# Fused quantised cross-attention and top-2 expert FFN kernel in raw Bass: semaphore hand-offs for the router softmax, the output-bank recycling and the final store

A Trainium2 kernel in raw Bass, reviewed for correctness before it was run.

## The reference

~~~python
import numpy as np
import jax
import jax.numpy as jnp
def _softmax(x, axis=-1):
    return jax.nn.softmax(x, axis=axis)
def _gelu(x):
    return jax.nn.gelu(x, approximate=True)
def _silu(x):
    return jax.nn.silu(x)
def _sigmoid(x):
    return jax.nn.sigmoid(x)
def _layernorm(x, axis=-1, eps=1e-05):
    m = jnp.mean(x, axis=axis, keepdims=True)
    v = jnp.var(x, axis=axis, keepdims=True)
    return (x - m) / jnp.sqrt(v + eps)
def _scatter_add(tgt, idx, src, axis=0):
    return tgt.at[idx].add(src)
def _segment_sum(src, seg, n):
    return jax.ops.segment_sum(src, seg, n)
kernel_name = 'mk_xattn_ffn_d1_seqx_r4_90013c'
def setup_inputs(seed: int=0):
    np.random.seed(seed)
    _w = jnp.asarray
    def _rec_inputs():
        import jax
        import jax.numpy as jnp
        _rk = jax.random.key(seed)
        x = -0.000125 + 0.9999 * jax.random.normal(jax.random.fold_in(_rk, 1), (4, 512, 512), jnp.float32)
        _lenS = 512 - jax.random.randint(jax.random.fold_in(_rk, 7), (4,), 0, max(1, 512 // 4) + 1, jnp.int32)
        _lenS2 = 512 - jax.random.randint(jax.random.fold_in(_rk, 8), (4,), 0, max(1, 512 // 4) + 1, jnp.int32)
        fside_BxS2xS2_0 = -3.05549e-07 + 0.0199987 * jax.random.normal(jax.random.fold_in(_rk, 11), (4, 512, 512), jnp.float32)
        _ctx_1024P = jax.random.normal(jax.random.fold_in(_rk, 12), (4, 16, 256), jnp.float32)
        _ctx_1024c = jax.random.dirichlet(jax.random.fold_in(_rk, 512), 0.3 * jnp.ones((16,), jnp.float32), (4, 512))
        _ctx_1024t = jnp.einsum('bsk,bkd->bsd', _ctx_1024c, _ctx_1024P)
        _ctx_1024t = _ctx_1024t * jax.lax.rsqrt(jnp.mean(jnp.square(_ctx_1024t)) + 1e-12) * 0.953939
        ctx_1024 = 6.82029e-06 + 0.0200006 * (_ctx_1024t + 0.3 * jax.random.normal(jax.random.fold_in(_rk, 612), (4, 512, 256), jnp.float32))
        return (x, fside_BxS2xS2_0, ctx_1024)
    x, fside_BxS2xS2_0, ctx_1024 = _rec_inputs()
    def _L0_xattn_setup():
        import jax, jax.numpy as jnp
        import numpy as np
        EPS = 1e-06
        QMAX = 127.0
        def _smooth_quant_linear(x, w):
            amax_x = jnp.max(jnp.abs(x), axis=0)
            amax_w = jnp.max(jnp.abs(w), axis=0)
            s = jnp.sqrt(jnp.maximum(amax_x, EPS) / jnp.maximum(amax_w, EPS))
            s = jnp.maximum(s, EPS)
            xs = x / s
            ws = w * s
            x_scale = jnp.maximum(jnp.max(jnp.abs(xs), axis=-1, keepdims=True), EPS) / QMAX
            w_scale = jnp.maximum(jnp.max(jnp.abs(ws), axis=-1, keepdims=True), EPS) / QMAX
            x_q = jnp.clip(jnp.round(xs / x_scale), -QMAX, QMAX)
            w_q = jnp.clip(jnp.round(ws / w_scale), -QMAX, QMAX)
            return x_q @ w_q.T * x_scale * w_scale.T
        def _expert_forward(xe, guw, dw):
            h = _smooth_quant_linear(xe, guw)
            gate, up = jnp.split(h, 2, axis=-1)
            a = jax.nn.silu(gate) * up
            return _smooth_quant_linear(a, dw)
        key = jax.random.key(seed)
        k1, k2, k3 = jax.random.split(key, 3)
        E, T, D, I = (8, 512, 512, 256)
        x = jax.random.normal(k1, (E, T, D), dtype=jnp.float32)
        gate_up_weight = jax.random.normal(k2, (E, 2 * I, D), dtype=jnp.float32) * 0.02
        down_weight = jax.random.normal(k3, (E, D, I), dtype=jnp.float32) * 0.02
        return {'x': x, 'gate_up_weight': gate_up_weight, 'down_weight': down_weight}
    _L0_xattn_all = _L0_xattn_setup()
    _L0_xattn_in = {k: v for k, v in _L0_xattn_all.items() if k in ()}
    del _L0_xattn_all
    def _L0_ffn_setup():
        import jax, jax.numpy as jnp
        import numpy as np
        B, S, D = (2, 1024, 512)
        E, DFF = (8, 2048)
        TOP_K = 2
        key = jax.random.key(seed)
        ks = jax.random.split(key, 4)
        scale_in = 1.0 / np.sqrt(D)
        scale_ff = 1.0 / np.sqrt(DFF)
        return {'hidden_states': jax.random.normal(ks[0], (B, S, D), dtype=jnp.float32), 'gate_w': jax.random.normal(ks[1], (E, D), dtype=jnp.float32) * scale_in, 'w1': jax.random.normal(ks[2], (E, D, DFF), dtype=jnp.float32) * scale_in, 'b1': jnp.zeros((E, DFF), dtype=jnp.float32), 'w2': jax.random.normal(ks[3], (E, DFF, D), dtype=jnp.float32) * scale_ff, 'b2': jnp.zeros((E, D), dtype=jnp.float32)}
    _L0_ffn_all = _L0_ffn_setup()
    _L0_ffn_in = {k: v for k, v in _L0_ffn_all.items() if k in ('gate_w', 'w1', 'b1', 'w2', 'b2')}
    del _L0_ffn_all
    return {'x': x, 'fside_BxS2xS2_0': fside_BxS2xS2_0, 'ctx_1024': ctx_1024, 'L0_ffn_gate_w': _L0_ffn_in['gate_w'], 'L0_ffn_w1': _L0_ffn_in['w1'], 'L0_ffn_b1': _L0_ffn_in['b1'], 'L0_ffn_w2': _L0_ffn_in['w2'], 'L0_ffn_b2': _L0_ffn_in['b2']}
def reference(x, fside_BxS2xS2_0, ctx_1024, L0_ffn_gate_w, L0_ffn_w1, L0_ffn_b1, L0_ffn_w2, L0_ffn_b2):
    import jax
    import jax.numpy as jnp
    def _L0_xattn_ref(x, gate_up_weight, down_weight):
        import jax, jax.numpy as jnp
        import numpy as np
        EPS = 1e-06
        QMAX = 127.0
        def _smooth_quant_linear(x, w):
            amax_x = jnp.max(jnp.abs(x), axis=0)
            amax_w = jnp.max(jnp.abs(w), axis=0)
            s = jnp.sqrt(jnp.maximum(amax_x, EPS) / jnp.maximum(amax_w, EPS))
            s = jnp.maximum(s, EPS)
            xs = x / s
            ws = w * s
            x_scale = jnp.maximum(jnp.max(jnp.abs(xs), axis=-1, keepdims=True), EPS) / QMAX
            w_scale = jnp.maximum(jnp.max(jnp.abs(ws), axis=-1, keepdims=True), EPS) / QMAX
            x_q = jnp.clip(jnp.round(xs / x_scale), -QMAX, QMAX)
            w_q = jnp.clip(jnp.round(ws / w_scale), -QMAX, QMAX)
            return x_q @ w_q.T * x_scale * w_scale.T
        def _expert_forward(xe, guw, dw):
            h = _smooth_quant_linear(xe, guw)
            gate, up = jnp.split(h, 2, axis=-1)
            a = jax.nn.silu(gate) * up
            return _smooth_quant_linear(a, dw)
        return jax.vmap(_expert_forward)(x, gate_up_weight, down_weight)
    def _L0_ffn_ref(hidden_states, gate_w, w1, b1, w2, b2):
        import jax, jax.numpy as jnp
        import numpy as np
        B, S, D = (2, 1024, 512)
        E, DFF = (8, 2048)
        TOP_K = 2
        b, s, d = hidden_states.shape
        x = hidden_states.reshape(-1, d)
        router_logits = x @ gate_w.T
        _, sel = jax.lax.top_k(router_logits.sum(axis=0), TOP_K)
        rw = jax.nn.softmax(router_logits[:, sel].astype(jnp.float32), axis=1)
        rw = rw.astype(x.dtype)
        w1s, b1s = (w1[sel], b1[sel])
        w2s, b2s = (w2[sel], b2[sel])
        h = jax.nn.gelu(jnp.einsum('nd,kdf->knf', x, w1s) + b1s[:, None, :])
        y = jnp.einsum('knf,kfd->knd', h, w2s) + b2s[:, None, :]
        out = jnp.einsum('nk,knd->nd', rw, y)
        return out.reshape(b, s, -1)
    x = x + _L0_xattn_ref(_layernorm(x, axis=-1), fside_BxS2xS2_0, ctx_1024)
    x = x + _L0_ffn_ref(_layernorm(x, axis=-1), L0_ffn_gate_w, L0_ffn_w1, L0_ffn_b1, L0_ffn_w2, L0_ffn_b2)
    return x
_drawn_inputs = setup_inputs
def setup_inputs(seed=0):
    import zlib
    import numpy as np
    out = dict(_drawn_inputs(seed))
    spreads = {'L0_ffn_b1': (0.0, 0.1), 'L0_ffn_b2': (0.0, 0.1)}
    factors = {}
    for name, (base, spread) in spreads.items():
        noise = np.random.default_rng([zlib.crc32(name.encode()), seed]).standard_normal(out[name].shape)
        drawn = base * np.exp(spread * noise) if base else spread * noise
        out[name] = jnp.asarray(drawn.astype(out[name].dtype))
    for name, factor in factors.items():
        out[name] = (out[name] * factor).astype(out[name].dtype)
    return out
~~~

## The kernel before

This version failed with a data race:

~~~text
RaceCondition: Single-core race (core 0)
READ(lsub) without proper synchronization with prior op WRITE(lsub) which is DVE instruction #318, but this READ is only synchronized with DVE instructions through #317.
Prior Instruction I-3700 : DVE TensorTensor out=[dt.float32@lsub_set+16:[[32, 128], [1, 16]]] in=[dt.float32@lk_set+16:[[32, 128], [1, 16]], dt.float32@lmax_set:[[16, 128], [1, 16]]] op=AluOpType.subtract  update:S[lsub_ready]++1
Current Instruction I-681 :  PL TensorTensor wait:S[lsub_ready]>=1 out=[dt.float32@lexp_set:[[32, 128], [1, 32]]] in=[dt.float32@euler_set:[[32, 128], [1, 32]], dt.float32@lsub_set:[[32, 128], [1, 32]]] op=AluOpType.pow  update:S[lexp_ready]++1
~~~

Parts that the change does not touch are left out, as marked.

~~~python
from contextlib import ExitStack
import concourse.bass as bass
from concourse import mybir
ALU = mybir.AluOpType
ACT = mybir.ActivationFunctionType
F32 = mybir.dt.float32
F32R = mybir.dt.float32r
BF16 = mybir.dt.bfloat16
U32 = mybir.dt.uint32
AX = mybir.AxisListType
ds = bass.ds
P = 128
QEPS = 1e-06
QMAX = 127.0
LN_EPS = 1e-05
ROUND = 12582912.0
EULER = 2.718281828459045
def xattn_ffn(
    nc: bass.Bass,
    x: bass.AP,
    gate_up: bass.AP,
    ctx_w: bass.AP,
# ... lines 23 to 28 left out
):
    B, T, D = x.shape
    O = gate_up.shape[1]
    I = ctx_w.shape[2]
    E, _, DFF = w1.shape
    TOPK = 2
    LANES = 2
    ROUNDS = B // LANES
    TT = T // P
    KD = D // P
    KI = I // P
    OT = O // P
    NT = B * TT
    FT = 4
    GROUPS = DFF // (FT * P)
    PAIRS = TOPK * GROUPS // 2
# ... lines 45 to 52 left out
    with ExitStack() as ctx:
        def sb(name, shape, dt=F32, stack=ctx):
            return stack.enter_context(nc.sbuf_tensor(name, shape, dt))
        def sem(name):
            return ctx.enter_context(nc.semaphore(name))
        def lanes(name):
            return [sem(f"{name}{q}") for q in range(LANES)]
        bank = [ctx.enter_context(nc.psum_tensor(f"bank{i}", [P, 512], F32)) for i in range(8)]
        res = sb("res", [P, NT, D])
        xt_hi = sb("xt_hi", [P, KD, B * T], F32R)
        xt_lo = sb("xt_lo", [P, KD, B * T], F32R)
        ident = sb("ident", [P, P])
        ones = sb("ones", [P, P])
        iota8 = sb("iota8", [P, E])
        neg_half = sb("neg_half", [P, 4])
        half = sb("half", [P, 4])
        euler = sb("euler", [P, TOPK * NT])
        gw_rows = sb("gw_rows", [E, D])
        gwt_hi = sb("gwt_hi", [P, KD, E], F32R)
        gwt_lo = sb("gwt_lo", [P, KD, E], F32R)
        logits_t = sb("logits_t", [E, B * T])
        logit_part = sb("logit_part", [E, B])
        logit_sum = sb("logit_sum", [E, 1])
        sum_row = sb("sum_row", [P, E])
        top_v = sb("top_v", [P, 8])
        top_i = sb("top_i", [P, 8], U32)
        top_f = sb("top_f", [P, 8])
        onehot = sb("onehot", [P, TOPK, E])
        picked = sb("picked", [P, NT, E])
        lk = sb("lk", [P, TOPK, NT])
        lmax = sb("lmax", [P, NT])
        lsub = sb("lsub", [P, TOPK, NT])
        lexp = sb("lexp", [P, TOPK, NT])
        lden = sb("lden", [P, NT])
        lrec = sb("lrec", [P, NT])
        rw = sb("rw", [P, PAIRS, NT])
        b1_rows = sb("b1_rows", [TOPK * GROUPS * FT, P])
        b1_col = sb("b1_col", [P, TOPK * GROUPS * FT])
        early = ExitStack()
        def lane_sb(name, shape, dt=F32):
            return [sb(f"{name}{q}", shape, dt, early) for q in range(LANES)]
        wt = lane_sb("wt", [P, OT, D])
        cx = lane_sb("cx", [P, OT, I])
        xn = lane_sb("xn", [P, TT, D])
        xs = lane_sb("xs", [P, TT, D])
        ws = lane_sb("ws", [P, OT, D])
        xq = lane_sb("xq", [P, KD, T], BF16)
        wq = lane_sb("wq", [P, KD, O], BF16)
        av = lane_sb("av", [P, TT, I])
        wsc_row = lane_sb("wsc_row", [P, O])
        amax_x = lane_sb("amax_x", [P, D])
        amax_w = lane_sb("amax_w", [P, D])
        amax_c = lane_sb("amax_c", [P, I])
        stats = lane_sb("stats", [P, TT, 6])
        mv = lane_sb("mv", [P, TT, 2])
        var_e = lane_sb("var_e", [P, TT])
        rstd = lane_sb("rstd", [P, TT])
        nmr = lane_sb("nmr", [P, TT])
        cmax = lane_sb("cmax", [P, 2, KD])
        cmax_c = lane_sb("cmax_c", [P, KI])
        cclip = lane_sb("cclip", [P, 2, KD])
        crec = lane_sb("crec", [P, KD])
        ratio = lane_sb("ratio", [P, KD])
        sroot = lane_sb("sroot", [P, KD])
        smooth = lane_sb("smooth", [P, 2, KD])
        rmax = lane_sb("rmax", [P, 2, TT])
        scale = lane_sb("scale", [P, 2, TT])
        rscale = lane_sb("rscale", [P, 2, TT])
        early.close()
        raw1 = sb("raw1", [P, FT, KD, P])
        raw2 = sb("raw2", [P, FT, D])
        w1_hi = [sb(f"w1_hi{h}", [P, FT, KD, P], F32R) for h in range(2)]
        w1_lo = [sb(f"w1_lo{h}", [P, FT, KD, P], F32R) for h in range(2)]
        w2_hi = [sb(f"w2_hi{h}", [P, FT, D], F32R) for h in range(2)]
        w2_lo = [sb(f"w2_lo{h}", [P, FT, D], F32R) for h in range(2)]
        hid = [sb(f"hid{h}", [P, T]) for h in range(2)]
        h_hi = [sb(f"h_hi{h}", [P, T], F32R) for h in range(2)]
        h_lo = [sb(f"h_lo{h}", [P, T], F32R) for h in range(2)]
        b2_row = sb("b2_row", [P, TOPK, D])
        consts_ready = sem("consts_ready")
        own_wait = sem("own_wait")
        x_load = [sem(f"x_load{b}") for b in range(B)]
        wt_load = [sem(f"wt_load{b}") for b in range(B)]
        cx_load = [sem(f"cx_load{b}") for b in range(B)]
        gw_load = sem("gw_load")
        x_in, wt_in, cx_in = lanes("x_in"), lanes("wt_in"), lanes("cx_in")
        wt_used, cx_used = lanes("wt_used"), lanes("cx_used")
        dve_link = sem("dve_link")
        pool_link = sem("pool_link")
        gwt_ps, gwt_ready = sem("gwt_ps"), sem("gwt_ready")
        var_ready, rstd_ready, nmr_ready = lanes("var_ready"), lanes("rstd_ready"), lanes("nmr_ready")
        xn_ready = lanes("xn_ready")
        amaxw_ready, amaxx_ready = lanes("amaxw_ready"), lanes("amaxx_ready")
        amaxw_t, amaxx_t = lanes("amaxw_t"), lanes("amaxx_t")
        ratio_ready, root_ready, smooth_ready = lanes("ratio_ready"), lanes("root_ready"), lanes("smooth_ready")
        smooth_rows = lanes("smooth_rows")
        xscale_ready, wscale_ready = lanes("xscale_ready"), lanes("wscale_ready")
        xr_ready, wr_ready = lanes("xr_ready"), lanes("wr_ready")
        xt_ps, wt_ps = lanes("xt_ps"), lanes("wt_ps")
        xq_ready, wq_ready = lanes("xq_ready"), lanes("wq_ready")
        wrow_ps, wrow_ready = lanes("wrow_ps"), lanes("wrow_ready")
        prod_ready = lanes("prod_ready")
        gu_ready, silu_ready = lanes("gu_ready"), lanes("silu_ready")
        xn2t_ps, hi_ready, lo_ready = lanes("xn2t_ps"), lanes("hi_ready"), lanes("lo_ready")
        logit_ps, logit_ready = lanes("logit_ps"), lanes("logit_ready")
        sum_ready, sumrow_ps, top_ready = sem("sum_ready"), sem("sumrow_ps"), sem("top_ready")
        logcol_ps, lsub_ready, lexp_ready = sem("logcol_ps"), sem("lsub_ready"), sem("lexp_ready")
        raw1_load = [sem(f"raw1_load{s}") for s in range(FT)]
        raw2_load = [sem(f"raw2_load{s}") for s in range(FT)]
        b1_load, b2_load = sem("b1_load"), sem("b2_load")
        b1_ps, b1_ready = sem("b1_ps"), sem("b1_ready")
        raw_in = sem("raw_in")
        w_hi_ready, w_ready = sem("w_hi_ready"), sem("w_ready")
        up_ready, hid_ready, h_ready = sem("up_ready"), sem("hid_ready"), sem("h_ready")
        y_ready, y_free = sem("y_ready"), sem("y_free")
        out_ready = sem("out_ready")
        stored = sem("stored")
        up_bank, y_bank = bank[0:2], bank[4:8]
        STEPS = FT * B
        block = ctx.enter_context(nc.Block())
        @block.sync
        def _(sp):
            sp.dma_start(gw_rows[:, :], gate_w).then_inc(gw_load, 16)
            for r in range(ROUNDS):
                for q in range(LANES):
                    b = r * LANES + q
                    sp.dma_start(res[:, b * TT:(b + 1) * TT, :], x_v[b]).then_inc(x_load[b], 16)
                    if r:
                        sp.wait_ge(wt_used[q], r)
                    sp.dma_start(wt[q][:, :, :], wt_v[b]).then_inc(wt_load[b], 16)
                    if r:
                        sp.wait_ge(cx_used[q], r)
                    sp.dma_start(cx[q][:, :, :], cx_v[b]).then_inc(cx_load[b], 16)
                for q in range(LANES):
                    b = r * LANES + q
                    sp.wait_ge(x_load[b], 16)
                    sp.sem_inc(x_in[q], 1)
                    sp.wait_ge(wt_load[b], 16)
                    sp.sem_inc(wt_in[q], 1)
                    sp.wait_ge(cx_load[b], 16)
                    sp.sem_inc(cx_in[q], 1)
            sp.wait_ge(top_ready, 1)
            expert = [sp.value_load(top_i[0:1, k:k + 1], min_val=0, max_val=E - 1) for k in range(TOPK)]
            def load_unit(e, u, s):
                sp.dma_start(raw1[:, s, :, :], w1_v[ds(e, 1), ds(u, 1)].rearrange("e u p k f -> (e u p) k f")
                             ).then_inc(raw1_load[s], 16)
                sp.dma_start(raw2[:, s, :], w2_v[ds(e, 1), ds(u, 1)].rearrange("e u f d -> (e u f) d")
                             ).then_inc(raw2_load[s], 16)
            for s in range(FT):
                load_unit(expert[0], s, s)
                if s == 0:
                    for k in range(TOPK):
                        sp.dma_start(b1_rows[k * GROUPS * FT:(k + 1) * GROUPS * FT, :],
                                     b1_v[ds(expert[k], 1)].rearrange("e u f -> (e u) f")).then_inc(b1_load, 16)
            for k in range(TOPK):
                sp.dma_start(b2_row[:, k, :], b2[ds(expert[k], 1), :].to_broadcast([P, D])).then_inc(b2_load, 16)
            for s in range(FT):
                sp.wait_ge(raw1_load[s], 16)
                sp.sem_inc(raw_in, 1)
                sp.wait_ge(raw2_load[s], 16)
                sp.sem_inc(raw_in, 1)
            for g in range(1, TOPK * GROUPS):
                for s in range(FT):
                    sp.wait_ge(w_ready, 2 * ((g - 1) * FT + s) + 2)
                    load_unit(expert[g // GROUPS], (g % GROUPS) * FT + s, s)
                    sp.wait_ge(raw1_load[s], 16 * (g + 1))
                    sp.sem_inc(raw_in, 1)
                    sp.wait_ge(raw2_load[s], 16 * (g + 1))
                    sp.sem_inc(raw_in, 1)
            for b in range(B - 1):
                sp.wait_ge(out_ready, (b + 1) * TT)
                sp.dma_start(out_v[b], res[:, b * TT:(b + 1) * TT, :]).then_inc(stored, 16)
            for j in range(TT):
                sp.wait_ge(out_ready, (B - 1) * TT + j + 1)
                sp.dma_start(out_v[B - 1, :, j, :], res[:, (B - 1) * TT + j, :]).then_inc(stored, 16)
            sp.wait_ge(stored, 16 * (B - 1 + TT))
        @block.gpsimd
        def _(pool):
            g = nc.gpsimd
            g.memset(ident[:, :], 0.0).then_inc(pool_link, 1)
            g.memset(ones[:, :], 1.0)
            g.memset(half[:, :], 0.5)
            g.memset(neg_half[:, :], -0.5)
            g.memset(euler[:, :], EULER)
            g.iota(iota8[:, :], pattern=[[1, E]], base=0, channel_multiplier=0,
                   allow_small_or_imprecise_dtypes=True)
            pool.wait_ge(pool_link, 1)
            g.affine_select(out=ident[:, :], in_=ident[:, :], compare_op=ALU.not_equal, fill=1.0, base=0,
                            pattern=[[-1, P]], channel_multiplier=1).then_inc(consts_ready, 1)
            def root(q, i, c, n):
                pool.wait_ge(ratio_ready[q], 2 * i + c)
                g.tensor_tensor(sroot[q][:, 0:n], ratio[q][:, 0:n], half[:, 0:n], ALU.pow).then_inc(root_ready[q], 1)
            def round_weight(q, i, c, n):
                pool.wait_ge(wscale_ready[q], 2 * i + c)
                pool.sem_inc(own_wait, 1)
                for j in range(OT):
                    v = ws[q][:, j, 0:n]
                    g.tensor_scalar(v, v, rscale[q][:, 1, j:j + 1], ROUND, ALU.mult, ALU.add
                                    ).then_inc(wr_ready[q], 1)
            def inv_std(q, i, c):
                pool.wait_ge(var_ready[q], 2 * i + c)
                g.tensor_tensor(rstd[q][:, :], var_e[q][:, :], neg_half[:, :], ALU.pow).then_inc(rstd_ready[q], 1)
            with pool.Fori(0, ROUNDS) as i:
                for q in range(LANES):
                    inv_std(q, i, 1)
                for q in range(LANES):
                    root(q, i, 1, KD)
                for q in range(LANES):
                    round_weight(q, i, 1, D)
                for q in range(LANES):
                    root(q, i, 2, KI)
                for q in range(LANES):
                    round_weight(q, i, 2, I)
                for q in range(LANES):
                    inv_std(q, i, 2)
            pool.wait_ge(lsub_ready, 1)
            g.tensor_tensor(lexp[:, :, :].rearrange("p k n -> p (k n)"), euler[:, :],
                            lsub[:, :, :].rearrange("p k n -> p (k n)"), ALU.pow).then_inc(lexp_ready, 1)
        @block.tensor
        def _(pe):
            t = nc.tensor
            def bk(q, k):
                return bank[4 * q + k]
            pe.wait_ge(consts_ready, 1)
            pe.wait_ge(gw_load, 16)
            for k in range(KD):
                last = t.transpose(bank[0][:, k * E:(k + 1) * E], gw_rows[:, k * P:(k + 1) * P], ident[0:E, 0:E])
            last.then_inc(gwt_ps, 1)
            def transpose_wmax(q, i):
                pe.wait_ge(amaxw_ready[q], i + 1)
                if q == 0:
                    pe.wait_ge(gwt_ready, 1)
                for k in range(KI):
                    t.transpose(bk(q, 1)[:, k * P:(k + 1) * P], amax_c[q][:, k * P:(k + 1) * P], ident[:, :])
                for k in range(KD):
                    last = t.transpose(bk(q, 0)[:, k * P:(k + 1) * P], amax_w[q][:, k * P:(k + 1) * P], ident[:, :])
                last.then_inc(amaxw_t[q], 1)
            def transpose_xmax(q, i, c, n, to):
                pe.wait_ge(amaxx_ready[q], 2 * i + c)
                for k in range(n):
                    last = t.transpose(bk(q, to)[:, k * P:(k + 1) * P], amax_x[q][:, k * P:(k + 1) * P], ident[:, :])
                last.then_inc(amaxx_t[q], 1)
            def spread(dst, col):
                return t.matmul(dst, col.to_broadcast([P, P]), ident[:, :], start=True, stop=True)
            def smooth_to_rows(q, i, c, n, to):
                pe.wait_ge(smooth_ready[q], 2 * i + c)
                for w in range(2):
                    b, o = to[w]
                    for k in range(n):
                        last = spread(bk(q, b)[:, o + k * P:o + (k + 1) * P], smooth[q][:, w, k:k + 1])
                last.then_inc(smooth_rows[q], 1)
            def transpose_x(q, i, c, n, to):
                base = i * (KD + KI) + (c - 1) * KD
                for k in range(n):
                    for j in range(TT):
                        if k == 0:
                            pe.wait_ge(xr_ready[q], 2 * TT * i + TT * (c - 1) + j + 1)
                        last = t.transpose(bk(q, to[k])[:, j * P:(j + 1) * P], xs[q][:, j, k * P:(k + 1) * P],
                                           ident[:, :])
                    last.then_inc(xt_ps[q], 1)
                return base
            def transpose_w(q, i, c, n, to, free):
                for k in range(n):
                    if free is not None:
                        free(k)
                    for j in range(OT):
                        if k == 0:
                            pe.wait_ge(wr_ready[q], 2 * OT * i + OT * (c - 1) + j + 1)
                        last = t.transpose(bk(q, to[k])[:, j * P:(j + 1) * P], ws[q][:, j, k * P:(k + 1) * P],
                                           ident[:, :])
                    last.then_inc(wt_ps[q], 1)
            def scales_to_row(q, i, c, to):
                pe.wait_ge(wscale_ready[q], 2 * i + c)
                for j in range(OT):
                    last = spread(bk(q, to)[:, j * P:(j + 1) * P], scale[q][:, 1, j:j + 1])
                last.then_inc(wrow_ps[q], 1)
            NQ = KD + KI
            def product(q, i, c, n):
                done = NQ * i + (KD if c == 1 else NQ)
                pe.wait_ge(xq_ready[q], done)
                pe.wait_ge(wq_ready[q], done)
                pe.wait_ge(wrow_ready[q], 2 * i + c)
                for j in range(TT):
                    for k in range(n):
                        last = t.matmul(bk(q, j)[:, 0:O], xq[q][:, k, j * P:(j + 1) * P], wq[q][:, k, :],
                                        start=(k == 0), stop=(k == n - 1))
                    last.then_inc(prod_ready[q], 1)
            def transpose_xn2(q, i):
                for k in range(KD):
                    for j in range(TT):
                        if k == 0:
                            pe.wait_ge(xn_ready[q], 2 * TT * i + TT + j + 1)
                        last = t.transpose(bk(q, k)[:, j * P:(j + 1) * P], xn[q][:, j, k * P:(k + 1) * P],
                                           ident[:, :])
                    last.then_inc(xn2t_ps[q], 1)
            def router(q, i):
                pe.wait_ge(lo_ready[q], KD * i + KD)
                at = (LANES * i + q) * T
                n = 0
                for k in range(KD):
                    for a, v in ((gwt_hi, xt_hi), (gwt_hi, xt_lo), (gwt_lo, xt_hi)):
                        last = t.matmul(bk(q, 3)[0:E, :], a[:, k, :], v[:, k, ds(at, T)],
                                        start=(n == 0), stop=(n == 3 * KD - 1))
                        n += 1
                last.then_inc(logit_ps[q], 1)
            with pe.Fori(0, ROUNDS) as i:
                for q in range(LANES):
                    transpose_wmax(q, i)
                for q in range(LANES):
                    transpose_xmax(q, i, 1, KD, 2)
                for q in range(LANES):
                    smooth_to_rows(q, i, 1, KD, ((2, 0), (3, 0)))
                for q in range(LANES):
                    transpose_x(q, i, 1, KD, (0, 1, 2, 3))
                for q in range(LANES):
                    pe.wait_ge(xq_ready[q], NQ * i + 1)
                    scales_to_row(q, i, 1, 0)
                    def free(k, q=q):
                        if k < KD - 1:
                            pe.wait_ge(xq_ready[q], NQ * i + k + 2)
                        else:
                            pe.wait_ge(wrow_ready[q], 2 * i + 1)
                    transpose_w(q, i, 1, KD, (1, 2, 3, 0), free)
                for q in range(LANES):
                    product(q, i, 1, KD)
                for q in range(LANES):
                    transpose_xmax(q, i, 2, KI, 0)
                for q in range(LANES):
                    smooth_to_rows(q, i, 2, KI, ((1, 0), (1, I)))
                for q in range(LANES):
                    transpose_x(q, i, 2, KI, (2, 3))
# ... lines 384 to 394 left out
            t.matmul(bank[1][:, 0:E], logit_sum[:, 0:1].to_broadcast([E, P]), ident[0:E, 0:E],
                     start=True, stop=True).then_inc(sumrow_ps, 1)
            for n in range(NT):
                last = t.transpose(bank[3][:, n * E:(n + 1) * E], logits_t[:, n * P:(n + 1) * P], ident[0:E, 0:E])
            last.then_inc(logcol_ps, 1)
            pe.wait_ge(b1_load, 16 * TOPK)
            t.transpose(bank[2][:, 0:TOPK * GROUPS * FT], b1_rows[:, :],
                        ident[0:TOPK * GROUPS * FT, 0:TOPK * GROUPS * FT]).then_inc(b1_ps, 1)
            def up(group, h, f, at):
                pe.wait_ge(w_ready, 2 * (group * FT + f) + 1)
# ... lines 405 to 411 left out
            def down(group, h, f, b):
                pe.wait_ge(w_ready, 2 * (group * FT + f) + 2)
                pe.wait_ge(h_ready, group * STEPS + b * FT + f + 1)
                for j in range(TT):
                    if f == 0:
                        pe.wait_ge(y_free, group * NT + b * TT + j + 1)
                    n = 0
                    for a, v in ((h_hi, w2_hi), (h_hi, w2_lo), (h_lo, w2_hi)):
# ... lines 420 to 425 left out
            def pair_of_groups(p, final):
                for h in range(2):
                    group = 2 * p + h
                    with pe.Fori(0, B - 1) as b:
                        for f in range(FT):
                            if f < FT - 1:
                                up(group, h, f + 1, b * T)
                            else:
                                up(group, h, 0, b * T + T)
                            down(group, h, f, b)
# ... lines 436 to 446 left out
        def _(act):
# ... lines 448 to 464 left out
            NQ = KD + KI
# ... lines 466 to 505 left out
            for f in range(FT):
                split_hi(f, (raw1[:, f], w1_hi[0][:, f]), (raw2[:, f], w2_hi[0][:, f]))
                if f == 0:
                    act.wait_ge(b1_ps, 1)
                    s.copy(b1_col[:, :], bank[2][:, 0:TOPK * GROUPS * FT]).then_inc(b1_ready, 1)
                    act.wait_ge(b1_ready, 1)
            def pair_of_groups(p, final):
# ... lines 513 to 533 left out
        def _(dve):
# ... lines 535 to 537 left out
            chain = [0, 0]
            def link(ins):
                chain[0] += 1
                ins.then_inc(dve_link, 1)
                dve.wait_ge(dve_link, chain[1] + chain[0])
            dve.wait_ge(gwt_ps, 1)
# ... lines 544 to 546 left out
            def moments(q, i, c):
                b = LANES * i + q
                dve.sem_inc(own_wait, 1)
                for j in range(TT):
                    ins = v.bn_stats(stats[q][:, j, :], res[:, ds(b * TT + j, 1), :].rearrange("p o d -> p (o d)"))
                link(ins)
                dve.sem_inc(own_wait, 1)
                for j in range(TT):
                    ins = v.bn_aggr(mv[q][:, j, :], stats[q][:, j, :])
                link(ins)
                v.tensor_scalar(var_e[q][:, :], mv[q][:, :, 1], LN_EPS, None, ALU.add).then_inc(var_ready[q], 1)
            def neg_mean(q, i, c):
# ... lines 559 to 588 left out
            NQ = KD + KI
# ... lines 590 to 594 left out
            def dequant(q, i, c, dst, ready):
                dve.wait_ge(wrow_ready[q], 2 * i + c)
                for j in range(TT):
                    dve.wait_ge(prod_ready[q], 2 * TT * i + TT * (c - 1) + j + 1)
                    ins = v.scalar_tensor_tensor(out=dst[:, j, :], in0=bk(q, j)[:, :],
                                                 scalar=scale[q][:, 0, j:j + 1], in1=wsc_row[q][:, :],
                                                 op0=ALU.mult, op1=ALU.mult)
                    ins.then_inc(ready, 1)
            with dve.Fori(0, ROUNDS) as i:
                chain[:] = [0, LINKS * i + 1]
# ... lines 605 to 622 left out
                    v.tensor_reduce(amax_x[q][:, :], xn[q][:, :, :].rearrange("p j d -> p d j"), AX.X, ALU.max,
                                    apply_absolute_value=True).then_inc(amaxx_ready[q], 1)
                for q in range(LANES):
                    smoothing(q, i, 1, KD, 2)
                for q in range(LANES):
                    inverse(q, i, 1, KD)
                for q in range(LANES):
                    scaled(q, i, 1, D, xn[q][:, :, :], wt[q][:, :, :], ((2, 0), (3, 0)), wt_used)
                for q in range(LANES):
                    integers_w(q, i, 1, KD, (1, 2, 3, 0))
                for q in range(LANES):
                    dequant(q, i, 1, xn[q], gu_ready[q])
                for q in range(LANES):
                    dve.wait_ge(silu_ready[q], i + 1)
                    link(v.tensor_tensor(av[q][:, :, :], av[q][:, :, :], xn[q][:, :, I:O], ALU.mult))
                    v.tensor_copy(cmax[q][:, 1, 0:KI], cmax_c[q][:, :])
                    v.tensor_reduce(amax_x[q][:, 0:I], av[q][:, :, :].rearrange("p j d -> p d j"), AX.X, ALU.max,
                                    apply_absolute_value=True).then_inc(amaxx_ready[q], 1)
                for q in range(LANES):
                    smoothing(q, i, 2, KI, 0)
                for q in range(LANES):
                    inverse(q, i, 2, KI)
                for q in range(LANES):
                    scaled(q, i, 2, I, av[q][:, :, :], cx[q][:, :, :], ((1, 0), (1, I)), cx_used)
                for q in range(LANES):
                    integers_w(q, i, 2, KI, (0, 1))
                for q in range(LANES):
                    dequant(q, i, 2, xs[q], dve_link)
                    chain[0] += TT
                    dve.wait_ge(dve_link, chain[1] + chain[0])
                    r = res[:, ds((LANES * i + q) * TT, TT), :]
                    link(v.tensor_tensor(r, r, xs[q][:, :, :], ALU.add))
                    moments(q, i, 2)
                for q in range(LANES):
                    neg_mean(q, i, 2)
                for q in range(LANES):
                    at = (LANES * i + q) * T
                    for k in range(KD):
                        dve.wait_ge(hi_ready[q], KD * i + k + 1)
                        v.tensor_tensor(xt_lo[:, k, ds(at, T)], bk(q, k)[:, :],
                                        xt_hi[:, k, ds(at, T)].bitcast(F32), ALU.subtract
                                        ).then_inc(lo_ready[q], 1)
                assert chain[0] == LINKS, chain[0]
            chain[:] = [0, LINKS * ROUNDS + 1]
            for q in range(LANES):
                dve.wait_ge(logit_ready[q], ROUNDS)
            v.tensor_reduce(logit_sum[:, :], logit_part[:, :], AX.X, ALU.add).then_inc(sum_ready, 1)
            dve.wait_ge(sumrow_ps, 1)
            link(v.tensor_copy(sum_row[:, :], bank[1][:, 0:E]))
            link(v.max(top_v[:, :], sum_row[:, :]))
            v.max_index(top_i[:, :], top_v[:, :], sum_row[:, :]).then_inc(top_ready, 1)
            dve.wait_ge(top_ready, 1)
            def split_lo(n, w1_at, w2_at):
                dve.wait_ge(w_hi_ready, 2 * n + 1)
                v.tensor_tensor(w1_at[2], w1_at[0], w1_at[1].bitcast(F32), ALU.subtract).then_inc(w_ready, 1)
                dve.wait_ge(w_hi_ready, 2 * n + 2)
                v.tensor_tensor(w2_at[2], w2_at[0], w2_at[1].bitcast(F32), ALU.subtract).then_inc(w_ready, 1)
            for f in range(FT):
                split_lo(f, (raw1[:, f], w1_hi[0][:, f], w1_lo[0][:, f]), (raw2[:, f], w2_hi[0][:, f], w2_lo[0][:, f]))
                if f == 0:
                    link(v.tensor_copy(top_f[:, :], top_i[:, :]))
                    for k in range(TOPK):
                        link(v.tensor_scalar(onehot[:, k, :], iota8[:, :], top_f[:, k:k + 1], None, ALU.is_equal))
                    dve.wait_ge(logcol_ps, 1)
                    cols = bank[3][:, 0:NT * E].rearrange("p (n e) -> p n e", e=E)
                    for k in range(TOPK):
                        link(v.tensor_tensor(picked[:, :, :], cols,
                                             onehot[:, k:k + 1, :].to_broadcast([P, NT, E]), ALU.mult))
                        link(v.tensor_reduce(lk[:, k, :], picked[:, :, :], AX.X, ALU.add))
                    link(v.tensor_tensor(lmax[:, :], lk[:, 0, :], lk[:, 1, :], ALU.max))
                    for k in range(TOPK):
                        v.tensor_tensor(lsub[:, k, :], lk[:, k, :], lmax[:, :], ALU.subtract).then_inc(lsub_ready, 1)
            dve.wait_ge(lexp_ready, 1)
            link(v.tensor_tensor(lden[:, :], lexp[:, 0, :], lexp[:, 1, :], ALU.add))
            link(v.reciprocal(lrec[:, :], lden[:, :]))
            for p in range(PAIRS):
                ins = v.tensor_tensor(rw[:, p, :], lexp[:, p * TOPK // PAIRS, :], lrec[:, :], ALU.mult)
            link(ins)
            dve.sem_inc(y_free, TT)
            def pair_of_groups(p, final):
                for h in range(2):
                    group = 2 * p + h
                    last_group = final and h == 1
                    with dve.Fori(0, B) as b:
                        for f in range(FT):
                            step = group * STEPS + b * FT + f
                            dve.wait_ge(hid_ready, 2 * step + 2)
                            v.tensor_tensor(h_lo[f % 2][:, :], hid[f % 2][:, :], h_hi[f % 2][:, :].bitcast(F32),
                                            ALU.subtract).then_inc(h_ready, 1)
                            nxt = 1 - h
                            if f == 2 and not last_group:
                                n = (group + 1) * FT + b
                                dve.wait_ge(w_hi_ready, 2 * n + 2)
                                v.tensor_tensor(w1_lo[nxt][:, ds(b, 1)], raw1[:, ds(b, 1)],
                                                w1_hi[nxt][:, ds(b, 1)].bitcast(F32), ALU.subtract
                                                ).then_inc(w_ready, 1)
                                v.tensor_tensor(w2_lo[nxt][:, ds(b, 1)], raw2[:, ds(b, 1)],
                                                w2_hi[nxt][:, ds(b, 1)].bitcast(F32), ALU.subtract
                                                ).then_inc(w_ready, 1)
                            if last_group and f < TOPK:
                                for j in range(TT):
                                    k = f
                                    r = res[:, ds(b * TT + j, 1), :].rearrange("p o d -> p (o d)")
                                    ins = v.scalar_tensor_tensor(
                                        out=r, in0=b2_row[:, k, :], scalar=rw[:, k * (PAIRS // TOPK), ds(b * TT + j, 1)],
                                        in1=r, op0=ALU.mult, op1=ALU.add)
                                ins.then_inc(dve_link, 1)
                                dve.wait_ge(dve_link, chain[1] + chain[0] + TOPK * b + f + 1)
                        for j in range(TT):
                            dve.wait_ge(y_ready, group * NT + b * TT + j + 1)
                            r = res[:, ds(b * TT + j, 1), :].rearrange("p o d -> p (o d)")
                            ins = v.scalar_tensor_tensor(
                                out=r, in0=y_bank[j][:, :], scalar=rw[:, p, ds(b * TT + j, 1)] if final else
                                rw[:, ds(p, 1), ds(b * TT + j, 1)].rearrange("p a b -> p (a b)"),
                                in1=r, op0=ALU.mult, op1=ALU.add)
                            ins.then_inc(out_ready if last_group else y_free, 1)
            dve.wait_ge(b2_load, 16 * TOPK)
            with dve.Fori(0, PAIRS - 1) as p:
                pair_of_groups(p, False)
            pair_of_groups(PAIRS - 1, True)
LINKS = 60
_INS = ["x", "fside_BxS2xS2_0", "ctx_1024", "L0_ffn_gate_w", "L0_ffn_w1", "L0_ffn_b1", "L0_ffn_w2", "L0_ffn_b2"]
_OUT = (4, 512, 512)
def kernel(**inputs):
    import numpy as np
    import concourse.bacc as bacc
    from concourse.bass_utils import run_bass_kernel_spmd
    nc = bacc.Bacc("TRN2", target_bir_lowering=False, num_devices=1, dynamic_dma_scratch_size=1024)
    arrays, args = {}, []
    for name in _INS:
        a = np.ascontiguousarray(inputs[name])
        arrays[f"in_{name}"] = a
        args.append(nc.dram_tensor(f"in_{name}", a.shape, mybir.dt.from_np(a.dtype), kind="ExternalInput").ap())
    args.append(nc.dram_tensor("out_x", _OUT, F32, kind="ExternalOutput").ap())
    xattn_ffn(nc, *args)
    r = run_bass_kernel_spmd(nc, [arrays], core_ids=[0])
    return r.results[0]["out_x"]
~~~

## The change

The kernel runs a smooth-quantised gate/up/down block on two lanes, then a layernorm, a top-2 router and two experts whose weights stream in as split fp32r high and low parts. This revision makes the GpSimd exponential wait for both router-difference writes. It also counts every evacuation of the FFN output banks on one semaphore, `y_free`, in all eight groups. The store loop takes its thresholds from that same count, offset by everything that precedes the last group.

~~~diff
--- before.py
+++ after.py
@@ -164,9 +164,8 @@
         raw_in = sem("raw_in")
         w_hi_ready, w_ready = sem("w_hi_ready"), sem("w_ready")
         up_ready, hid_ready, h_ready = sem("up_ready"), sem("hid_ready"), sem("h_ready")
         y_ready, y_free = sem("y_ready"), sem("y_free")
-        out_ready = sem("out_ready")
         stored = sem("stored")
         up_bank, y_bank = bank[0:2], bank[4:8]
         STEPS = FT * B
         block = ctx.enter_context(nc.Block())
@@ -218,13 +217,14 @@
                     sp.wait_ge(raw1_load[s], 16 * (g + 1))
                     sp.sem_inc(raw_in, 1)
                     sp.wait_ge(raw2_load[s], 16 * (g + 1))
                     sp.sem_inc(raw_in, 1)
+            before = TT + (TOPK * GROUPS - 1) * NT
             for b in range(B - 1):
-                sp.wait_ge(out_ready, (b + 1) * TT)
+                sp.wait_ge(y_free, before + (b + 1) * TT)
                 sp.dma_start(out_v[b], res[:, b * TT:(b + 1) * TT, :]).then_inc(stored, 16)
             for j in range(TT):
-                sp.wait_ge(out_ready, (B - 1) * TT + j + 1)
+                sp.wait_ge(y_free, before + (B - 1) * TT + j + 1)
                 sp.dma_start(out_v[B - 1, :, j, :], res[:, (B - 1) * TT + j, :]).then_inc(stored, 16)
             sp.wait_ge(stored, 16 * (B - 1 + TT))
         @block.gpsimd
         def _(pool):
@@ -264,9 +264,9 @@
                 for q in range(LANES):
                     round_weight(q, i, 2, I)
                 for q in range(LANES):
                     inv_std(q, i, 2)
-            pool.wait_ge(lsub_ready, 1)
+            pool.wait_ge(lsub_ready, TOPK)
             g.tensor_tensor(lexp[:, :, :].rearrange("p k n -> p (k n)"), euler[:, :],
                             lsub[:, :, :].rearrange("p k n -> p (k n)"), ALU.pow).then_inc(lexp_ready, 1)
         @block.tensor
         def _(pe):
@@ -734,9 +734,9 @@
                             ins = v.scalar_tensor_tensor(
                                 out=r, in0=y_bank[j][:, :], scalar=rw[:, p, ds(b * TT + j, 1)] if final else
                                 rw[:, ds(p, 1), ds(b * TT + j, 1)].rearrange("p a b -> p (a b)"),
                                 in1=r, op0=ALU.mult, op1=ALU.add)
-                            ins.then_inc(out_ready if last_group else y_free, 1)
+                            ins.then_inc(y_free, 1)
             dve.wait_ge(b2_load, 16 * TOPK)
             with dve.Fori(0, PAIRS - 1) as p:
                 pair_of_groups(p, False)
             pair_of_groups(PAIRS - 1, True)
~~~

## The check

The check is the build for the chip, then a run in the instruction-level simulator with its race detector on. The run must end, and the outputs must be finite and agree with the reference within bounds. The ways it can end:

A. it passes
B. a data race: two accesses to the same memory (SBUF, PSUM or DRAM) that nothing orders, a PSUM bank conflict among them
C. a semaphore race: a wait that different increments can meet, or an increment or clear that is not ordered with a wait and can change what the wait sees
D. deadlock or hang: instructions wait on each other for ever, whether the build finds the cycle, the simulator stops, or the run times out
E. NaN or inf turns up in an output or on the way
F. wrong values: finite, but they differ from the reference by more than the check allows
G. a read of memory that was never written or still holds another tile's data, or an access out of bounds
H. the build refuses the kernel: no space, an operand or instruction that the hardware rules do not allow, or a check of the builder such as low-precision accumulation
I. the chip stops the program with an error

## The review, before the run

**Router softmax.** DVE writes `lsub` in two instructions, each with `.then_inc(lsub_ready, 1)`. Pool reads both rows in one `pow`. It now waits with `pool.wait_ge(lsub_ready, TOPK)`, which is 2, the exact total. Only DVE increments this semaphore, in order, so the reported race is closed. DVE reads `lexp` only after `lexp_ready`. `lden`, `lrec` and the last `rw` write are each linked.

**`y_free` counts.** FT=4, GROUPS=4, NT=16, TT=4 and there are 8 groups.
- DVE seeds 4 with `dve.sem_inc(y_free, TT)` and adds 16 per group, ending at 132.
- PE waits for `group * NT + b * TT + j + 1`, so the evacuation four indices earlier, of the same bank, is complete.
- In group 7, b=1, j=0 PE needs 117, but groups 0 to 6 plus the seed give only 116. With a separate `out_ready` the last group would have stalled there. `ins.then_inc(y_free, 1)` in every group supplies the missing counts. The highest PE wait is 128.
- All increments come from DVE in program order and nothing clears the semaphore, so a second waiter (SP) adds no ambiguity.

**Store.** `before` is 4 + 7·16 = 116. Batch b is stored at 116 + 4(b+1), after its four last-group evacuations. The final batch goes row by row at 129 to 132. `stored` receives 7·16 = 112, which is the final wait.

**`res` accumulation on DVE.** Group g rereads a row written in group g−1. `y_ready` comes from PE, which had waited on a `y_free` value covering that write, so the order is transitive. In group 7 the b2 additions come before `y_ready`. The path there is `hid_ready`, ACT, then `up` of (7, b, 0), which PE issues after `down(·, f=0)` of the preceding batch. That wait covers evacuations through index 107 + 4b, while the row needs 99 + 4b. The two b2 additions and the evacuation are separated by the `dve_link` wait with `TOPK * b + f + 1`, two increments per trip.

**Hidden double buffers.** PE issues up(s+1) then down(s), so up(s+2) follows down(s), which waited for `h_ready` at s+1. This protects `hid`, `h_hi`, `h_lo` and both `up_bank` banks from early reuse, provided ACT waits on `up_ready`.

**Weight stream.** SP reloads slot s after `w_ready` reaches `2 * ((g - 1) * FT + s) + 2`, so both DVE subtractions are complete and, through `w_hi_ready`, ACT's reads too. DVE splits unit `(group + 1) * FT + b` at f=2. B equals FT, so each group prepares exactly four units. The last group skips this. No wait cycle was found among SP, ACT, DVE and PE.

**PSUM handover.** Banks 4 to 7 are first written by `down` after the `y_free` seed, which follows DVE's waits on both `logit_ready` lanes. Bank 1 is reused by `up` only after `w_ready`, later in DVE order than the `sum_row` copy. No bank is shared unguarded.

**Overlaid SBUF.** The FFN tiles reuse the early lane tiles. Loads begin after `top_ready`, which sits behind both logit lanes. The earlier run had already begun using this region.

**Numerics and indices.** `rw` for pair p uses `p * TOPK // PAIRS`, giving 0, 0, 1, 1, which matches `group // GROUPS`. b2 uses rows 0 and 2 of `rw`. Three-term fp32r products keep nearly fp32 accuracy.

**Build.** The change alters wait values, the semaphore of the two store waits and one increment target. All visible uses of `out_ready` are removed.

**Least trusted place.** It is the ACT half of `pair_of_groups`, which is not shown. It must meet the `w_hi_ready` counts. The visible consumers imply a consistent protocol, but most of the FFN loop lies beyond the earlier stop.

A 0.75, B 0.08, C 0.03, D 0.04, E 0.01, F 0.06, G 0.01, H 0.01, I 0.01

Forecast: A.

## The result

The version passed the check.

## Why

**Router softmax.** The earlier run decides this place. DVE writes `lsub` in two instructions, each with `.then_inc(lsub_ready, 1)`. The tool said the Pool read was "only synchronized with DVE instructions through #317" while the second write was #318. Now `pool.wait_ge(lsub_ready, TOPK)` waits for 2, the whole total, from one engine in program order. The passing run shows the reported race gone.

**PE's bank recycling.** `y_free` starts at 4 from `dve.sem_inc(y_free, TT)` and gains 16 in each of eight groups, so it ends at 132. PE waits for `group * NT + b * TT + j + 1` before its first matmul into an output bank. That value means evacuations through the index four earlier are done, and those include the one from the same bank.

In group 7 at b=1, j=0 the wait is for 117. The seed and groups 0 to 6 supply 116. `ins.then_inc(y_free, 1)` in the last group supplies the rest.

In the version before, that line gave the last group's counts to `out_ready`. By count, PE would have waited for 117 for ever. DVE would have stalled behind it in the same batch: PE issues `up` for f=2 after that wait, so, as far as the printed lines show, DVE would stop at `hid_ready` for f=2, before any `y_ready` wait. That is not run: the earlier version stopped at the race, well before group 7. Mending only the `lsub` wait would therefore, by this count, have exchanged the race for a hang.

**Store thresholds.** `before = TT + (TOPK * GROUPS - 1) * NT` is 4 + 112 = 116, the value when group 6 has ended. Batch b is stored at 116 + 4(b + 1), when its own four last-group evacuations are complete. The rows of the last batch go at 129 to 132.

Without the `TT` term, batch 0 would have been released at 116, before its last-group writes, and the DMA would have raced DVE on `res`. Not run.

**Two waiters on one semaphore.** PE and SP both wait on `y_free`. Only DVE increments it in the lines shown, no clear is shown, and both wait for "at least". Neither waiter therefore disturbs the other, and each threshold can be checked by itself.

**`res` on DVE.** An evacuation in group g adds to a row written 16 evacuations earlier. The `y_ready` it waits for follows a PE wait covering evacuations through the index four earlier, so the old write is included. In group 7 the b2 additions come before `y_ready`. They rely on `dve.wait_ge(hid_ready, 2 * step + 2)`, whose chain leads back to a PE wait covering index 107 + 4b, where 99 + 4b is needed. Their own order rests on the wait ending `TOPK * b + f + 1`. Because group 7 now counts on `y_free`, this chain continues past its first batch.

**Weights.** SP reloads a raw slot only after `sp.wait_ge(w_ready, 2 * ((g - 1) * FT + s) + 2)`, when both DVE subtractions of the old unit are done. There are 32 units and 64 increments, and PE's highest wait is 64.

**Not settled.** The ACT half of the group loop is not printed, so the order of its `hid` write, its `h_hi` write and its raw reads is known only from the pass. Only the combined change was run, so no run separates its parts. The PE lines that raise `up_ready` and `y_ready` are left out too, so the chains through them are inferred. The margin to the error bound is not shown.

## On a chip

The semaphore counts rest on the code and do not depend on timing, but no chip run is shown. The accuracy of the fp32r splits, the GpSimd `pow` and the activation functions on silicon is therefore open. The Trainium skill's page "PSUM — Partial Sum Buffer" says that two engines meeting in one bank and quadrant raise an error and can corrupt data, so bank order in the unprinted ACT lines matters there too.

## The review in hindsight

The forecast was right. The deciding step was to count `y_free` over all eight groups instead of stopping at the repaired `lsub` wait: "In group 7, b=1, j=0 PE needs 117, but groups 0 to 6 plus the seed give only 116." That showed the `out_ready` edit to be necessary, and the same total of 116 then confirmed the store thresholds.

The second useful step was to follow the b2 additions in group 7, which touch `res` before any `y_ready`, back through `hid_ready` to a PE wait with known numbers.

One sentence went too far. "No bank is shared unguarded" is stated flatly, although ACT also reads PSUM banks in lines that are not printed. The closing paragraph does name the ACT half as the least trusted place, so the caution was there but not in that line.

## What to carry to other kernels

When a wait is raised to cover several writes, count every increment of that semaphore: the earlier run shows that a threshold of one covers only the first of two writes. When the last trip of a loop increments a different semaphore, check whether any other engine still needs those counts in that trip. When a consumer moves to a running semaphore, derive its offset from all increments before its part, the initial seed included, and check the first and last thresholds with real numbers.
